# A change to a kernel

A Trainium2 kernel in raw Bass. Each change is traced through the code before it is run; then its result is given, and at the end why.

## The inputs

From the reference program:

~~~python
kernel_name = 'mk_hybrid_d1_jaxref_r8_8713a9'
~~~

The reference program's inputs, by name, type and shape:

~~~text
L0_attn_a_x: float32 [8, 256, 128]
L0_attn_a_Wq: float32 [128, 128]
L0_attn_a_bq: float32 [128]
L0_attn_a_Wk: float32 [128, 128]
L0_attn_a_bk: float32 [128]
L0_attn_a_Wv: float32 [128, 128]
L0_attn_a_bv: float32 [128]
L0_attn_a_Wo: float32 [128, 128]
L0_attn_a_bo: float32 [128]
L0_attn_b_W_K: float32 [16, 64, 128]
L0_attn_b_W_Q: float32 [16, 64, 128]
L0_attn_b_W_V: float32 [16, 64, 128]
L0_attn_b_W_O: float32 [128, 1024]
L0_ffn_centroids: float32 [8, 128]
L0_ffn_ln_g: float32 [8, 128]
L0_ffn_ln_b: float32 [8, 128]
L0_ffn_w1: float32 [8, 512, 128]
L0_ffn_b1: float32 [8, 512]
L0_ffn_w2: float32 [8, 128, 512]
L0_ffn_b2: float32 [8, 128]
~~~

## The kernel

This version passes the check below. Parts that the changes do not touch are left out, as marked.

~~~python
from contextlib import ExitStack
import concourse.bass as bass
from concourse import mybir
F32 = mybir.dt.float32
BF16 = mybir.dt.bfloat16
I32 = mybir.dt.int32
ALU = mybir.AluOpType
ACT = mybir.ActivationFunctionType
AX = mybir.AxisListType
P = 128
NB = 8
L = 256
T = L // P
NT = NB * T
D = 128
EPS = 1e-5
HA = 16
DHA = D // HA
OFFS = ((64, 32, 16, 8, 4, 2, 1, 0), (128, 64, 32, 16, 8, 4, 2, 1, 0))
ISCALE_A = float(DHA) ** -0.5
NU = NT // 4
UL = 4 * P
W_A = P + L
SLOTS = 10
CHUNK = 2 * NB * P
PRODS = 3
PAIRED = (((0, 0), (2, 0), (4, 0), (6, 0)), ((1, 0), (3, 0), (5, 0), (7, 0), (0, 1)))
ROUNDS = NB // 2
NR = T * ROUNDS
RP = 3
HB = 16
DHB = 64
NPAIR = HB // 2
STEPS = NPAIR // 2
RELOAD = ((0, 1), (1, 4), (4, 6), (6, 8))
RING = 4
BLOCKS = 3
MASKED = -1e30
NE = 8
F = 512
FC = F // P
NTOK = NB * L
NSLOT = (NTOK + NE * (P - 1)) // P
NDYN = NSLOT - NE
JMAX = NTOK // P - 1
GT = 4
NG = NT // GT
ROW = 2 * D + 2
WP = F + FC + 2
XR, WR, YR = 8, 4, 4
XS_AT = WR * WP + XR * ROW + 2 * F
SKIP = 4096.0
C_ID, C_BEFORE, C_CAUSAL, C_FIRST, C_UPTO = 0, 128, 256, 384, 392
C_SLOT = C_UPTO + NE * NE
C_NEXT = C_SLOT + NDYN
C_FULL = C_NEXT + NDYN
C_TOKEN = C_FULL + JMAX
C_PART = C_TOKEN + NT
C_REGION = C_PART + 1
C_COLS = C_REGION + GT * NE
def constants():
# ... lines 62 to 76 left out
    c[:, C_REGION:C_REGION + GT * NE] = np.tile(NTOK * e, GT)
    return c
def selections():
    import numpy as np
    r = np.arange(P)
    to = np.zeros((P, 2, 2 * HA), np.float32)
    for i in range(2):
        to[:, i, i * HA:(i + 1) * HA] = r[:, None] // DHA == np.arange(HA)[None]
    back = np.zeros((P, ROUNDS, P), np.float32)
    for k in range(ROUNDS):
        back[:, k] = (r[:, None] % 64 // HA == k) & (r[:, None] % HA == r[None] // DHA)
    return np.concatenate([to.reshape(P, -1), back.reshape(P, -1)], axis=1)
def view(tile, offset, dims, rows=P):
    step = tile[:].ap[0][0]
    return bass.AP(tile, offset, [[step, rows]] + [list(d) for d in dims])
class Own:
    def __init__(self, eng, sem, per):
        self.eng, self.sem, self.per, self.n = eng, sem, per, 0
    def turn(self, b):
        assert self.n in (0, self.per)
        self.base, self.n = b * self.per, 0
    def after(self, ins):
        self.n += 1
        assert self.n <= self.per
        ins.then_inc(self.sem, 1)
        self.eng.wait_ge(self.sem, self.base + self.n)
def need(eng, sem, n):
    if not isinstance(n, int) or n > 0:
        eng.wait_ge(sem, n)
def hybrid_layer(nc, x_in, w_a, wo_a, b_a, bo_a, w_b, wo_b, cent, w1, w2, b2, sel_in, const, out):
    ctx = ExitStack()
    with ctx:
        def sb(name, shape, dt=F32):
            return ctx.enter_context(nc.sbuf_tensor(name, shape, dt))
        def sem(name):
            return ctx.enter_context(nc.semaphore(name))
        def sems(prefix, names):
            return [sem(prefix + n) for n in names.split()]
        ps = ctx.enter_context(nc.psum_tensor("ps", [P, 8 * 512], F32))
        wide = ps
        bank = [ps[:, (5 + i) * 512:(6 + i) * 512] for i in range(3)]
        cst = sb("cst", [P, C_COLS])
# ... lines 119 to 147 left out
        before = sb("before", [P, P], BF16)
# ... lines 149 to 160 left out
        pack = sb("pack", [P, NT * ROW])
# ... lines 162 to 194 left out
        xs_dram = nc.dram_tensor("sorted_in", (NE * NTOK, ROW), F32, kind="Internal").ap()
        x_dram = nc.dram_tensor("after_ffn", (NTOK, D), F32, kind="Internal").ap()
# ... lines 197 to 222 left out
        def loaded(tile, engine, limit):
            return nc.values_load_multi_w_load_instructions(
                tile[0:1, :], engines=[engine], min_val=0, max_val=limit,
                skip_runtime_bounds_check_because="clamped on the chip to this range")[1]
        def landed(k, s, ring, total=NSLOT):
            return 16 * (k * ((total - 1 - s % ring) // ring + 1) + s // ring)
        def wait_all(eng, sem_list, k, total):
            for i, sm in enumerate(sem_list):
                eng.wait_ge(sm, landed(k + 1, i, len(sem_list), total))
        def w1_of(s):
            return (wps, s * WP) if s < NE else (wring[(s - NE) % WR], 0)
# ... lines 234 to 240 left out
        def at(b, j):
            return (b + j // STEPS, j % STEPS)
        def nth(n):
            return n[0] * STEPS + n[1]
        def ok(n):
            return not isinstance(n[0], int) or 0 <= n[0] < NB
        def all_steps(step, lead, tail):
            for i in range(-lead, NB * STEPS + tail):
                step(*at(0, i))
        def group_at(n):
            return divmod(nth(n) - 2 * STEPS - 1, 2 * STEPS)
        def place_of(k, p):
            return p if k == 0 else p % GT // 2 * NB + p // GT * 2 + p % 2
        def p_at(n, x, hh, t):
            return ((n[1] % 2 * 2 + x) * 2 + hh) * BLOCKS * P + t * P
        def m_at(n, x):
            return (n[1] % 2 * 2 + x) * 2 * T
        def some(b):
            return not isinstance(b, int) or 0 <= b < NB
        def least(b, n):
            return b if not isinstance(b, int) else min(b, n)
        def batch_at(place):
            return place % ROUNDS * 2 + place // ROUNDS
        def score_at(t, s):
            return s * P if t == 0 else 4 * 512 - (len(OFFS[1]) - s) * P
        def rest(t):
            return len(OFFS[t])
        def window(t, b, off):
            return b * W_A + P + t * P - off
        def e_bank(i):
            return (4, 6, 2)[i % 3] * 512
        def o_bank(r):
            return r // 2 % 2 * 512
        @block.sync
        def _(sp):
            xv = x_in.rearrange("b (t p) d -> t p b d", p=P)
            xr = xres[:].rearrange("p (n d) -> p n d", d=D)
            def load_x(i):
                sp.dma_start(xr[:, 4 * i:4 * i + 4, :], xv[i // 2][:, i % 2 * 4:i % 2 * 4 + 4, :]).then_inc(in_x[i], 16)
            load_x(0)
            sp.dma_start(cst[:], const).then_inc(in_c, 16)
            load_x(1)
            sp.dma_start(wa[:], w_a).then_inc(in_a, 16)
# ... lines 284 to 295 left out
            sp.dma_start(xs_dram.rearrange("(p n r) d -> p n (r d)", p=P, r=8),
                         view(zero, 0, [[0, NE * NTOK // P // 8], [1, 8 * ROW]])).then_inc(filled, 16)
            def slots(k):
                def load(s):
                    need(sp, f_ys, k * NSLOT + max(s - XR + 1, 0))
                    src = xs_dram[s * NTOK:s * NTOK + P, :] if s < NE else xs_dram[bass.ds(at_r[s - NE], P), :]
                    sp.dma_start(xs[s % XR][:], src).then_inc(f_ld[s % XR], 16)
                def load_w(d):
                    need(sp, f_y, k * NSLOT + (NE + d - WR + 1 if d >= WR else 0))
                    sp.dma_start(wring[d % WR][:], w1[:, bass.ds(at_w[d], WP)]).then_inc(f_wl[d % WR], 16)
                sp.wait_ge(f_sent, (k + 1) * NT * 16)
# ... lines 307 to 328 left out
        def _(pool):
# ... lines 330 to 334 left out
            pool.wait_ge(zeroed, 1)
            for u in range(NU):
                pool.wait_ge(a_ve, u + 1)
                nc.gpsimd.tensor_tensor(rstd[:, 4 * u:4 * u + 4], veps[:, 4 * u:4 * u + 4], mhalf[:, 0:4],
                                        ALU.pow).then_inc(a_rs, 1)
            own = Own(pool, own_sum, 1)
            def add_up(r):
                own.turn(r)
                pool.wait_ge(a_pv, 3 * r + 2)
                need(pool, a_sum, r)
                o = r % RP * 2 * SLOTS * P
                own.after(nc.gpsimd.tensor_tensor(view(sum4, 0, [[4 * P, 2], [1, 4 * P]]),
                                                  view(pv, o, [[SLOTS * P, 2], [1, 4 * P]]),
                                                  view(pv, o + 4 * P, [[SLOTS * P, 2], [1, 4 * P]]), ALU.add))
                need(pool, a_y, r - RP + 1)
                nc.gpsimd.tensor_tensor(view(sum2, r % RP * 4 * P, [[2 * P, 2], [1, 2 * P]]),
                                        view(sum4, 0, [[4 * P, 2], [1, 2 * P]]),
                                        view(sum4, 2 * P, [[4 * P, 2], [1, 2 * P]]), ALU.add).then_inc(a_sum, 1)
            for r in range(NR):
                add_up(r)
            def powers(k, g):
                pool.wait_ge(f_ve, k * NG + g + 1)
                c = 2 * g * GT
                nc.gpsimd.tensor_tensor(rr[:, c:c + 2 * GT], vv[:, c:c + 2 * GT], mhalf[:, 0:2 * GT],
                                        ALU.pow).then_inc(f_rs, 1)
            def dispatch(k, g, tiles=range(GT)):
                n = k * NG + g + 1
                pool.wait_ge(f_row, n)
                pool.wait_ge(f_vh, n)
                pool.wait_ge(f_res, n)
                pool.wait_ge(f_al, n)
                for i in tiles:
                    t = g * GT + i
                    nc.gpsimd.indirect_dma_start(
                        out=xs_dram, out_offset=bass.IndirectOffsetOnAxis(ap=row[:, t:t + 1], axis=0),
                        in_=pack[:, t * ROW:(t + 1) * ROW], in_offset=None).then_inc(f_sent, 16)
            def give_back(k, s, place):
                q = s % YR
                pool.wait_ge(f_ys, k * NSLOT + s + 1)
                nc.gpsimd.indirect_dma_start(
                    out=place, out_offset=bass.IndirectOffsetOnAxis(ap=dest[q][:, 0:1], axis=0),
                    in_=ys[q][:], in_offset=None, bounds_check=NTOK - 1, oob_is_err=False).then_inc(f_st[q], 16)
            pool.wait_ge(filled, 16)
            for g in range(NG):
                powers(0, g)
            for g in range(NG):
                dispatch(0, g)
            for s in range(NSLOT):
                give_back(0, s, x_dram)
            def powers_b(q):
                lo, n = RELOAD[q][0], RELOAD[q][1] - RELOAD[q][0]
                pool.wait_ge(n_ve, q + 1)
                nc.gpsimd.tensor_tensor(view(rstd, lo, [[NB, T], [1, n]]), view(veps, lo, [[NB, T], [1, n]]),
                                        view(mhalf, 0, [[n, T], [1, n]]), ALU.pow).then_inc(n_rs, 1)
            def divide(b, j):
                n = (b, j)
                for x in range(2):
                    pool.wait_ge(b_r, 2 * nth(n) + x + 1)
                    for t in range(T):
                        px = view(pb, p_at(n, x, 0, t), [[BLOCKS * P, 2], [1, (t + 1) * P]])
                        last = nc.gpsimd.tensor_tensor(
                            px, px, view(prec, m_at(n, x) + t * 2, [[1, 2], [0, (t + 1) * P]]), ALU.mult)
                    last.then_inc(b_n, 1)
            def step(b, j):
                n = (b, j)
                divide(b, j)
                if n in ((0, 1), (0, 2)):
                    powers_b(j + 1)
                h, d = group_at(n)
                if 0 <= h < NG - 1 and d == 2:
                    powers(1, h)
                if 0 <= h < NG - 1 and d == 7:
                    dispatch(1, h, [0])
                if 1 <= h and d < GT - 1:
                    dispatch(1, h - 1, [d + 1])
            for i in range(XR):
                pool.wait_ge(f_ld[i], landed(1, i, XR))
            powers_b(0)
            powers_b(1)
            all_steps(step, 0, 0)
            dispatch(1, NG - 2)
            powers(1, NG - 1)
            dispatch(1, NG - 1)
            for s in range(NSLOT):
                give_back(1, s, out.rearrange("b l d -> (b l) d"))
        @block.scalar
        def _(act):
            def turned(u):
                act.wait_ge(a_xT, u + 1)
                need(act, a_proj, 3 * (u - 1))
                nc.scalar.copy(xnT[:, u % 2 * UL:(u % 2 + 1) * UL], bank[0]).then_inc(a_xTs, 1)
            def projected(u, i):
                t, b = u // 2, u % 2 * 4
                rows = [[W_A, 4], [1, P]]
                dst = (view(qT, u * UL, [[P, 4], [1, P]]), view(kT, window(t, b, 0), rows),
                       view(vT, window(t, b, 0), rows))[i]
                act.wait_ge(a_proj, 3 * u + i + 1)
                nc.scalar.activation(dst, view(wide, (6, 7, 4)[i] * 512, [[P, 4], [1, P]]), ACT.Identity,
                                     bias=ba[:, i:i + 1]).then_inc(a_qkv, 1)
            def sum_values():
                act.wait_ge(a_qkv, 3 * NU)
                for b in range(NB):
                    v = vT[:, window(0, b, 0):window(0, b, 0) + L]
                    last = nc.scalar.activation(v, v, ACT.Identity, accum_out=vsum[:, b:b + 1])
                last.then_inc(a_vs, 1)
            def exps_a(t):
                act.wait_ge(a_lm, t + 1)
                e, n = t * SLOTS * P, rest(t) * P
                nc.scalar.activation(ex[:, e + n:e + n + P], smax[:, t * P:(t + 1) * P], ACT.Exp, scale=-ISCALE_A)
                nc.scalar.activation(ex[:, e:e + n], ex[:, e:e + n], ACT.Exp, scale=ISCALE_A).then_inc(a_e, 1)
# ... lines 445 to 447 left out
            nc.scalar.copy(region[:], cst[0:1, C_REGION:C_REGION + GT * NE])
            nc.scalar.copy(causal[:], cst[:, C_CAUSAL:C_CAUSAL + P]).then_inc(in_r, 1)
            turned(0)
            act.wait_ge(in_a, 5 * 16)
            act.wait_ge(zeroed, 1)
            for u in range(NU):
                projected(u, 0)
                projected(u, 1)
                if u + 1 < NU:
                    turned(u + 1)
                projected(u, 2)
            sum_values()
            for t in range(T):
                exps_a(t)
            def residual(k, g):
                n = k * NG + g + 1
                act.wait_ge(f_cf, n)
                for t in range(g * GT, (g + 1) * GT):
                    x = place_of(k, t) * D
                    last = nc.scalar.activation(pack[:, t * ROW + D:t * ROW + 2 * D], xres[:, x:x + D],
                                                ACT.Identity, bias=shift[:, t:t + 1], scale=plus[:, t:t + 1])
                last.then_inc(f_res, 1)
            def turned_v(k, g):
                n = k * NG + g
                act.wait_ge(f_vT, n + 1)
                need(act, f_aff, n)
                nc.scalar.copy(vTt[:], bank[k][:]).then_inc(f_vTs, 1)
            def exps(k, g):
                act.wait_ge(f_am, k * NG + g + 1)
                nc.scalar.activation(ea[:, g * GT:(g + 1) * GT], arg[:, g * GT:(g + 1) * GT],
                                     ACT.Exp).then_inc(f_ea, 1)
            def ffn(k):
                def normed(s):
                    m = k * NSLOT + s
                    tile, c = w1_of(s)
                    act.wait_ge(f_tx, m + 1)
                    need(act, f_h, m - 1)
                    if s >= NE:
                        act.wait_ge(f_wl[(s - NE) % WR], landed(k, s - NE, WR, NDYN) + 16)
                    nc.scalar.activation(xsT[s % 2][:], turned_ps[s % 2][:, 0:P], ACT.Identity,
                                         bias=tile[:, c + F + FC + 1:c + F + FC + 2],
                                         scale=tile[:, c + F + FC:c + F + FC + 1]).then_inc(f_xs, 1)
                def hidden(s):
                    m = k * NSLOT + s
                    tile, b = w1_of(s)
                    act.wait_ge(f_h, m + 1)
                    need(act, f_y, m - 1)
                    for c in (0, 1):
                        last = nc.scalar.activation(hT[s % 2][:, c * P:(c + 1) * P],
                                                    hid_act[s % 2][:, c * P:(c + 1) * P], ACT.Relu,
                                                    bias=tile[:, b + F + c:b + F + c + 1])
                    last.then_inc(f_ha, 1)
                normed(0)
                normed(1)
                for s in range(NSLOT):
                    hidden(s)
                    if s + 2 < NSLOT:
                        normed(s + 2)
            for g in range(NG + 1):
                if g < NG:
                    residual(0, g)
                    turned_v(0, g)
                if g > 0:
                    exps(0, g - 1)
            act.wait_ge(in_f, 4 * 16)
            ffn(0)
            def exp_b(n, x):
                act.wait_ge(b_mx, 2 * nth(n) + x + 1)
                for hh in range(2):
                    for t in range(T):
                        o, m = p_at(n, x, hh, t), m_at(n, x) + t * 2 + hh
                        c = (2 * x + hh) * 512 + t * P
                        last = nc.scalar.activation(pb[:, o:o + (t + 1) * P], wide[:, c:c + (t + 1) * P], ACT.Exp,
                                                    bias=nmax[:, m:m + 1], accum_out=psum[:, m:m + 1])
                last.then_inc(b_e, 1)
            def copy_p(n, x, hh):
                act.wait_ge(b_t, 4 * nth(n) + 2 * x + 2 - hh)
                need(act, b_pv, nth(n))
                c = (2 * x + hh) * BLOCKS * P
                nc.scalar.copy(pT[:, c:c + BLOCKS * P], bank[hh][:, 0:BLOCKS * P]).then_inc(b_pa, 1)
            def step(b, j):
                n, n1 = (b, j), at(b, j + 1)
# ... lines 530 to 539 left out
                if 0 <= h < NG - 1 and d == 3:
                    turned_v(1, h)
                    residual(1, h)
                if 0 <= h < NG - 1 and d == 5:
                    exps(1, h)
            act.wait_ge(f_sent, NT * 16)
            all_steps(step, 1, 0)
            residual(1, NG - 1)
            turned_v(1, NG - 1)
            exps(1, NG - 1)
            ffn(1)
        @block.tensor
        def _(pe):
            def turn_xn(u):
                pe.wait_ge(a_xn, u + 1)
                need(pe, a_xTs, u)
                for i in range(4):
                    c = u % 2 * UL + i * D
                    last = nc.tensor.transpose(bank[0][:, i * P:(i + 1) * P], xn[:, c:c + D], ident)
                last.then_inc(a_xT, 1)
            def project(u):
                pe.wait_ge(a_xTs, u + 1)
                for i, dst in enumerate((bank[1], bank[2], jb)):
                    need(pe, a_qkv, 3 * (u - 1) + i + 1)
                    nc.tensor.matmul(dst, wa[:, i * D:(i + 1) * D], xnT[:, u % 2 * UL:(u % 2 + 1) * UL], start=True,
                                     stop=True).then_inc(a_proj, 1)
# ... lines 566 to 577 left out
            def z_at(t):
                return wide[:, t * 512:t * 512 + P]
            def total(t):
                n, e = rest(t), t * SLOTS * P
                pe.wait_ge(a_df, t + 1)
                for s in range(n):
                    last = nc.tensor.matmul(z_at(t), ident, ex[:, e + s * P:e + (s + 1) * P], start=s == 0,
                                            stop=s == n - 1)
                last.then_inc(a_z, 1)
            def expand(i):
# ... lines 588 to 600 left out
                last.then_inc(a_ex, 1)
            def out_a(r):
                t, k = r // ROUNDS, r % ROUNDS
                pe.wait_ge(a_sum, r + 1)
                pe.wait_ge(a_pv, 3 * r + 3)
                if k % 2 == 0:
                    need(pe, a_x, r // 2 - 1)
                    nc.tensor.matmul(wide[:, o_bank(r):o_bank(r) + 512], view(cst, C_ID, [[0, P]], rows=1),
                                     view(bo_r, 0, [[0, 4], [1, D]], rows=1), start=True, stop=False,
                                     skip_group_check=True)
                for j in range(2):
                    o = o_bank(r) + (2 * k + j) % 4 * P
                    q = (r % RP * 2 + j) * 2 * P
                    slots = [sum2[:, q + s * P:q + (s + 1) * P] for s in range(2)]
                    for s in range(8, rest(t) + 1):
                        c = (r % RP * 2 + j) * SLOTS * P + s * P
                        slots.append(pv[:, c:c + P])
                    for i, slot in enumerate(slots):
                        last = nc.tensor.matmul(wide[:, o:o + P], slot, woa[:],
                                                start=False, stop=i == len(slots) - 1,
                                                skip_group_check=True)
                last.then_inc(a_y, 1)
# ... lines 623 to 625 left out
            pe.wait_ge(in_a, 5 * 16)
            for u in range(NU):
                project(u)
                if u + 2 < NU:
                    turn_xn(u + 2)
            for c in range(len(PAIRED[0])):
                score(0, c)
            for c in range(len(PAIRED[1])):
                if c == 3:
                    total(0)
                if c == len(PAIRED[1]) - 1:
                    pe.wait_ge(a_lm, 1)
                score(1, c)
            pe.wait_ge(a_qkv, 3 * NU)
            for i in range(3 * NR):
                expand(i)
                if i >= 8 and i % 3 == 2:
                    out_a((i - 8) // 3)
                if i == 8:
                    total(1)
            out_a(NR - 2)
            out_a(NR - 1)
            def turn_v(k, g):
                pe.wait_ge(f_vh, k * NG + g + 1)
                need(pe, f_vTs, k * NG + g)
                for i in range(GT):
                    t = g * GT + i
                    last = nc.tensor.transpose(bank[k][:, i * P:(i + 1) * P], pack[:, t * ROW:t * ROW + D], ident)
                last.then_inc(f_vT, 1)
            def affinity(k, g):
                pe.wait_ge(f_vTs, k * NG + g + 1)
                for i in range(GT):
                    c = aff_at[k][g] + i * NE
                    last = nc.tensor.matmul(wide[:, c:c + NE], vTt[:, i * P:(i + 1) * P], cent_s[:], start=True, stop=True)
                last.then_inc(f_aff, 1)
            def rank(k, g):
                pe.wait_ge(f_oh, k * NG + g + 1)
                need(pe, f_hs, k * NG + g)
                need(pe, f_row, k * NG + g - 1)
                c = g * GT * NE
                to, at = wide, rank_at[k][g]
                nc.tensor.matmul(to[:, at:at + GT * NE], before[:], onehot[:, c:c + GT * NE], start=True,
                                 stop=False, skip_group_check=True)
                for i in range(GT - 1):
                    nc.tensor.matmul(view(to, at + (i + 1) * NE, [[NE, GT - 1 - i], [1, NE]]), ones_bf[:],
                                     view(onehot, c + i * NE, [[0, GT - 1 - i], [1, NE]]), start=False, stop=False,
                                     skip_group_check=True)
                for h in range(g):
                    nc.tensor.matmul(view(to, at, [[NE, GT], [1, NE]]), ones_bf[:],
                                     view(hsum, h * NE, [[0, GT], [1, NE]]), start=False, stop=False,
                                     skip_group_check=True)
                nc.tensor.matmul(to[:, at:at + GT * NE], ones_bf[0:1, :], region[:], start=False, stop=True,
                                 skip_group_check=True).then_inc(f_rank, 1)
            def totals(k):
                pe.wait_ge(f_hs, (k + 1) * NG)
                for h in range(NG):
                    last = nc.tensor.matmul(wide[:, total_at:total_at + NE], ones_bf[:],
                                            hsum[:, h * NE:(h + 1) * NE], start=h == 0, stop=h == NG - 1)
                last.then_inc(f_total, 1)
            def ffn(k):
                def turn_x(s):
                    m = k * NSLOT + s
                    pe.wait_ge(f_ld[s % XR], landed(k, s, XR) + 16)
                    need(pe, f_xs, m - 1)
                    nc.tensor.transpose(turned_ps[s % 2][:, 0:P], xs[s % XR][:, 0:D],
                                        ident).then_inc(f_tx, 1)
                def hidden(s):
                    m = k * NSLOT + s
                    tile, b = w1_of(s)
                    pe.wait_ge(f_xs, m + 1)
                    need(pe, f_ha, m - 1)
                    need(pe, f_hv, m - 1)
                    for c in range(FC):
                        last = nc.tensor.matmul((hid_act, hid_dve)[c // 2][s % 2][:, c % 2 * P:(c % 2 + 1) * P],
                                                tile[:, b + c * P:b + (c + 1) * P], xsT[s % 2][:], start=True,
                                                stop=True)
                    last.then_inc(f_h, 1)
                def output(s):
                    m = k * NSLOT + s
                    pe.wait_ge(f_ha, m + 1)
                    pe.wait_ge(f_hv, m + 1)
                    need(pe, f_ys, m - 1)
                    for c in range(FC):
                        w = w2s[:, s * F + c * D:s * F + (c + 1) * D] if s < NE else \
                            w2s[:, bass.ds(at_e[s - NE] + c * D, D)]
                        last = nc.tensor.matmul(wide[:, s % 2 * 512:s % 2 * 512 + D], hT[s % 2][:, c * P:(c + 1) * P], w,
                                                start=c == 0, stop=c == FC - 1)
                    last.then_inc(f_y, 1)
                turn_x(0)
                turn_x(1)
                for s in range(NSLOT):
                    hidden(s)
                    if s + 2 < NSLOT:
                        turn_x(s + 2)
                    if s > 0:
                        if s - 1 == NE - 2:
                            pe.wait_ge(f_tab, k + 1)
                            at_e = loaded(own_w2, mybir.EngineType.PE, (NE - 1) * F)
                        output(s - 1)
                output(NSLOT - 1)
            pe.wait_ge(a_x, NU)
            pe.wait_ge(in_r, 1)
            pe.wait_ge(in_f, 4 * 16)
            for g in range(NG + 1):
                if g < NG:
                    turn_v(0, g)
                if g > 0:
                    rank(0, g - 1)
                if g < NG:
                    affinity(0, g)
            totals(0)
            ffn(0)
            def turn_xb(b):
                pe.wait_ge(b_xn, b + 1)
                need(pe, b_pa, 3 * STEPS * b - 6)
                for t in range(T):
                    last = nc.tensor.transpose(bank[1][:, t * P:(t + 1) * P], xn[:, t * D:(t + 1) * D], ident)
                last.then_inc(b_xT, 1)
            def project_qk(n, x):
                need(pe, b_qk, 2 * nth(n) + x)
                if n[1] == 0:
                    pe.wait_ge(b_xTs, n[0] + 1)
                for i in range(2):
                    c = i * HB * DHB + (2 * n[1] + x) * P
                    last = nc.tensor.matmul(jb[:, i * L:(i + 1) * L], wb[:, c:c + P], xnT[:, 0:L], start=True, stop=True)
                last.then_inc(b_j, 1)
            def project_v(n, b, i):
                need(pe, b_z, nth(n))
                need(pe, b_v, nth(n) + 2)
                c = 2 * HB * DHB + i // 2 * 512
                nc.tensor.matmul(bank[2][:], xnT[:, i % 2 * P:(i % 2 + 1) * P], wb[:, c:c + 512], start=True,
                                 stop=True).then_inc(b_vp, 1)
            def out_proj_b(n):
                need(pe, b_z, nth(n))
                if ok(n):
                    pe.wait_ge(b_pd, nth(n) + 1)
                for t in range(T):
                    for p in range(NPAIR):
                        last = nc.tensor.matmul(bank[0][:, t * P:(t + 1) * P], zT[:, p * L + t * P:p * L + (t + 1) * P],
                                                wob[:, p * D:(p + 1) * D], start=p == 0, stop=p == NPAIR - 1)
                last.then_inc(b_o, 1)
            def scores_b(n, x):
                pe.wait_ge(b_qk, 2 * nth(n) + x + 1)
                need(pe, b_e, 2 * nth(n) + x - 1)
                r = (n[1] % 2 * 2 + x) * 2 * L
                for t in range(T):
                    for hh in range(2):
                        rows = slice(hh * DHB, (hh + 1) * DHB)
                        c = (2 * x + hh) * 512 + t * P
                        nc.tensor.matmul(wide[:, c:c + (t + 1) * P], qk[rows, r + t * P:r + (t + 1) * P],
                                         qk[rows, r + L:r + L + (t + 1) * P],
                                         start=t == 0, stop=False, skip_group_check=True)
            def mask_b(x):
                for hh in range(2):
                    last = nc.tensor.matmul(view(wide, (2 * x + hh) * 512, [[2 * P, 2], [1, P]]), id_bf[:],
                                            view(causal, 0, [[0, 2], [1, P]]), start=False, stop=True,
                                            skip_group_check=True)
                last.then_inc(b_s, 1)
# ... lines 784 to 866 left out
        def _(dve):
            def xtile(b, t):
                return xres[:, bass.ds((t * NB + b) * D, D)]
            def statistics(tiles, cols, done):
                for t in tiles:
                    last = nc.vector.bn_stats(stat[:, t * 6:(t + 1) * 6], xres[:, t * D:(t + 1) * D])
                lno.after(last)
                for t in tiles:
                    last = nc.vector.bn_aggr(mv[:, t * 2:(t + 1) * 2], stat[:, t * 6:(t + 1) * 6])
                lno.after(last)
                lo = tiles[0]
                nc.vector.tensor_scalar(view(veps, lo, cols), view(mv, 2 * lo + 1, [[2 * d, n] for d, n in cols]), EPS,
                                        None, ALU.add).then_inc(done, 1)
            lno = Own(dve, own_ln, 100)
            lno.turn(0)
            def norm_a(u):
                dve.wait_ge(a_rs, u + 1)
                need(dve, a_xT, u - 1)
                for i in range(4):
                    n = 4 * u + i
                    c = u % 2 * UL + i * D
                    last = nc.vector.tensor_scalar(xn[:, c:c + D], xres[:, n * D:(n + 1) * D], mv[:, 2 * n:2 * n + 1],
                                                   rstd[:, n:n + 1], ALU.subtract, ALU.mult)
                last.then_inc(a_xn, 1)
# ... lines 891 to 906 left out
            def less_max(t):
                n = rest(t)
                dve.wait_ge(a_s, (len(PAIRED[0]), len(PAIRED[0]) + len(PAIRED[1]))[t])
                m = smax[:, t * P:(t + 1) * P]
                smo.after(nc.vector.tensor_reduce(m, view(wide, score_at(t, 0), [[1, P], [P, n]]), AX.X, ALU.max))
                smo.after(nc.vector.tensor_scalar(m, m, 0.0, None, ALU.max))
                nc.vector.tensor_tensor(view(ex, t * SLOTS * P, [[P, n], [1, P]]),
                                        view(wide, score_at(t, 0), [[P, n], [1, P]]),
                                        view(smax, t * P, [[0, n], [1, P]]), ALU.subtract).then_inc(a_lm, 1)
            def differences(t):
                n, e = rest(t), t * SLOTS * P
                dve.wait_ge(a_e, t + 1)
                all_e = view(ex, e, [[P, n], [1, P]])
                nc.vector.tensor_tensor(all_e, all_e, view(ex, e + n * P, [[0, n], [1, P]]),
                                        ALU.subtract).then_inc(a_df, 1)
            def weights(t):
                n, e = rest(t), t * SLOTS * P
                dve.wait_ge(a_z, t + 1)
                e0 = ex[:, e + n * P:e + (n + 1) * P]
                smo.after(nc.vector.scalar_tensor_tensor(zall[:], e0, float(L), wide[:, t * 512:t * 512 + P], ALU.mult,
                                                         ALU.add))
                smo.after(nc.vector.reciprocal(zinv[:], zall[:]))
                w = view(ex, e, [[P, n + 1], [1, P]])
                nc.vector.tensor_tensor(w, w, view(zinv, 0, [[0, n + 1], [1, P]]), ALU.mult).then_inc(a_w, 1)
            def weigh_values(i):
                r, c = i // 3, i % 3
                t, k = r // ROUNDS, r % ROUNDS
                dve.wait_ge(a_ex, i + 1)
                if c == 0:
                    need(dve, a_y, r - RP + 1)
                for s in (4 * c, 4 * c + 2) if c < 2 else range(8, rest(t) + 1):
                    o, w = r % RP * 2 * SLOTS * P + s * P, e_bank(i) + (s - 4 * c) * P
                    if c < 2:
                        off = OFFS[t][s]
                        last = nc.vector.tensor_tensor(view(pv, o, [[SLOTS * P, 2], [P, 2], [1, P]]),
                                                       view(wide, w, [[512, 2], [P, 2], [1, P]]),
                                                       view(vT, window(t, 2 * k, off),
                                                            [[W_A, 2], [off - OFFS[t][s + 1], 2], [1, P]]), ALU.mult)
                    else:
                        v = view(vsum, 2 * k, [[1, 2], [0, P]]) if s == rest(t) else \
                            view(vT, window(t, 2 * k, OFFS[t][s]), [[W_A, 2], [1, P]])
                        last = nc.vector.tensor_tensor(view(pv, o, [[SLOTS * P, 2], [1, P]]),
                                                       view(wide, w, [[512, 2], [1, P]]), v, ALU.mult)
                last.then_inc(a_pv, 1)
            def residual_a(u):
                r = 2 * u + 1
                dve.wait_ge(a_y, r + 1)
                xu = xres[:, u * UL:(u + 1) * UL]
                nc.vector.tensor_tensor(xu, xu, wide[:, o_bank(r):o_bank(r) + UL], ALU.add).then_inc(a_x, 1)
            def quarter(u):
                dve.wait_ge(in_x[u], 16)
                statistics(range(4 * u, 4 * u + 4), [[1, 4]], a_ve)
            quarter(0)
            for u in range(NU):
                if u + 1 < NU:
                    quarter(u + 1)
                norm_a(u)
            for c in range(4):
                products(0, c)
            products(1, 0)
            products(1, 1)
            less_max(0)
            products(1, 2)
            differences(0)
            products(1, 3)
            products(1, 4)
            weights(0)
            less_max(1)
            dve.wait_ge(a_qkv, 3 * NU)
            dve.wait_ge(a_vs, 1)
            for r in range(NR):
                for c in range(3):
                    weigh_values(3 * r + c)
                if r == 1:
                    differences(1)
                if r == 2:
                    weights(1)
                if r in (3, 5, 7):
                    residual_a((r - 3) // 2)
            fo = Own(dve, own_f, 1000)
            fo.turn(0)
            def experts_of(tile, lo, n):
                return tile[:, lo * NE:(lo + n) * NE].rearrange("p (t e) -> p t e", e=NE)
            def means(k, g):
                lo = g * GT
                for t in range(lo, lo + GT):
                    x = place_of(k, t) * D
                    last = nc.vector.bn_stats(stat[:, t * 6:(t + 1) * 6], xres[:, x:x + D])
                fo.after(last)
                for t in range(lo, lo + GT):
                    last = nc.vector.bn_aggr(fmv[:, t * 2:(t + 1) * 2], stat[:, t * 6:(t + 1) * 6])
                fo.after(last)
            def spread(g):
                lo = g * GT
                var = view(fmv, 2 * lo + 1, [[2, GT]])
                one, two = vv[:, 2 * lo:2 * lo + GT], vv[:, 2 * lo + GT:2 * lo + 2 * GT]
                fo.after(nc.vector.tensor_scalar(one, var, EPS, None, ALU.add))
                fo.after(nc.vector.reciprocal(rv[:, lo:lo + GT], one))
                fo.after(nc.vector.tensor_tensor(var2[:, lo:lo + GT], var, rv[:, lo:lo + GT], ALU.mult))
                nc.vector.tensor_scalar(two, var2[:, lo:lo + GT], EPS, None, ALU.add).then_inc(f_ve, 1)
            def norm(k, g):
                lo = g * GT
                own = slice(lo, lo + GT)
                r1, r2 = rr[:, 2 * lo:2 * lo + GT], rr[:, 2 * lo + GT:2 * lo + 2 * GT]
                dve.wait_ge(f_rs, k * NG + g + 1)
                nc.vector.tensor_tensor(both[:, own], r1, r2, ALU.mult)
                nc.vector.tensor_scalar(plus[:, own], r1, 1.0, None, ALU.add)
                fo.after(nc.vector.scalar_tensor_tensor(shift[:, own], view(fmv, 2 * lo, [[2, GT]]), -1.0, r1,
                                                        ALU.mult, ALU.mult))
                nc.vector.tensor_tensor(root2[:, own], vv[:, 2 * lo + GT:2 * lo + 2 * GT], r2,
                                        ALU.mult).then_inc(f_cf, 1)
                for t in range(lo, lo + GT):
                    x = place_of(k, t) * D
                    last = nc.vector.tensor_scalar(pack[:, t * ROW:t * ROW + D], xres[:, x:x + D],
                                                   fmv[:, 2 * t:2 * t + 1], both[:, t:t + 1], ALU.subtract, ALU.mult)
                last.then_inc(f_vh, 1)
            def choose(k, g):
                lo = g * GT
                own = slice(lo, lo + GT)
                dve.wait_ge(f_aff, k * NG + g + 1)
                aff = view(wide, aff_at[k][g], [[NE, GT], [1, NE]])
                fo.after(nc.vector.tensor_reduce(amax[:, own], aff, AX.X, ALU.max))
                fo.after(nc.vector.tensor_tensor(experts_of(pick, lo, GT), aff, view(amax, lo, [[1, GT], [0, NE]]),
                                                 ALU.is_equal))
                fo.after(nc.vector.tensor_tensor(experts_of(pick2, lo, GT), experts_of(pick, lo, GT),
                                                 view(cst, C_FIRST, [[0, GT], [1, NE]]), ALU.mult))
                fo.after(nc.vector.tensor_reduce(pmax[:, own], experts_of(pick2, lo, GT), AX.X, ALU.max))
                nc.vector.tensor_tensor(experts_of(onehot, lo, GT), experts_of(pick2, lo, GT),
                                        view(pmax, lo, [[1, GT], [0, NE]]), ALU.is_equal).then_inc(f_oh, 1)
            def count(k, g):
                lo = g * GT
                own = slice(lo, lo + GT)
                dve.wait_ge(f_oh, k * NG + g + 1)
                with nc.allow_low_precision(reason="counts of at most GT, exact in bfloat16"):
                    nc.vector.tensor_reduce(hsum[:, g * NE:(g + 1) * NE], view(onehot, lo * NE, [[1, NE], [NE, GT]]),
                                            AX.X, ALU.add).then_inc(f_hs, 1)
                fo.after(nc.vector.scalar_tensor_tensor(arg[:, own], amax[:, own], -1.0, root2[:, own],
                                                        ALU.mult, ALU.mult))
                nc.vector.tensor_scalar(arg[:, own], arg[:, own], 80.0, None, ALU.min).then_inc(f_am, 1)
            def place(k, g):
                lo = g * GT
                own = slice(lo, lo + GT)
                dve.wait_ge(f_rank, k * NG + g + 1)
                fo.after(nc.vector.tensor_tensor(experts_of(pick, lo, GT), view(wide, rank_at[k][g], [[NE, GT], [1, NE]]),
                                                 experts_of(onehot, lo, GT), ALU.mult))
                fo.after(nc.vector.tensor_reduce(row_f[:, own], experts_of(pick, lo, GT), AX.X, ALU.add))
                nc.vector.tensor_copy(row[:, own], row_f[:, own]).then_inc(f_row, 1)
                dve.wait_ge(f_ea, k * NG + g + 1)
                fo.after(nc.vector.tensor_scalar(pmax[:, own], ea[:, own], 1.0, None, ALU.add))
                nc.vector.reciprocal(view(pack, lo * ROW + 2 * D, [[ROW, GT]]), pmax[:, own]).then_inc(f_al, 1)
            def tables(k):
                dve.wait_ge(f_total, k + 1)
# ... lines 1059 to 1070 left out
                fo.after(nc.vector.tensor_tensor(pa, view(end, 0, [[0, NDYN], [1, NE]]),
                                                 view(cst, C_SLOT, [[1, NDYN], [0, NE]]), ALU.is_le))
                fo.after(nc.vector.tensor_reduce(owner_f[:], pa, AX.X, ALU.add))
                nc.vector.tensor_scalar(own_wp[:], owner_f[:], float(NE - 1), float(WP), ALU.min, ALU.mult)
# ... lines 1075 to 1077 left out
                fo.after(nc.vector.tensor_reduce(first_f[:], pa2, AX.X, ALU.add))
                fo.after(nc.vector.tensor_tensor(first_f[:], first_f[:], cst[:, C_NEXT:C_NEXT + NDYN], ALU.add))
                nc.vector.tensor_scalar(first_r[:], first_f[:], float(NE * NTOK - P), None,
                                        ALU.min).then_inc(f_tab, 1)
                nc.vector.tensor_scalar(skip[:, 0:NE], total_s[:], cst[:, C_PART:C_PART + 1], SKIP, ALU.is_le,
                                        ALU.mult)
                nc.vector.tensor_tensor(step_v[:, 0:NE - 1], total_s[:, 1:NE], total_s[:, 0:NE - 1], ALU.subtract)
# ... lines 1085 to 1089 left out
                fo.after(nc.vector.scalar_tensor_tensor(valid[:], valid[:], total_s[:, 0:1],
                                                        cst[:, C_NEXT:C_NEXT + NDYN], ALU.add, ALU.subtract))
                fo.after(nc.vector.tensor_scalar(skip[:, NE:], valid[:], cst[:, C_PART:C_PART + 1], SKIP, ALU.is_le,
                                                 ALU.mult))
            def ffn(k):
                def before_y(s):
                    q = s % YR
                    dve.wait_ge(f_ld[s % XR], landed(k, s, XR) + 16)
                    need(dve, f_st[q], landed(k, s, YR))
                    t = xs[s % XR]
                    b2e = b2s[:, s * D:(s + 1) * D] if s < NE else b2s[:, bass.ds(at_e[s - NE] // FC, D)]
                    nc.vector.tensor_tensor(dest[q][:], t[:, 2 * D + 1:ROW], skip[:, s:s + 1], ALU.max)
                    fo.after(nc.vector.scalar_tensor_tensor(t[:, D:2 * D], b2e, t[:, 2 * D:2 * D + 1], t[:, D:2 * D],
                                                            ALU.mult, ALU.add))
                def hidden(s):
                    m = k * NSLOT + s
                    tile, b = w1_of(s)
                    dve.wait_ge(f_h, m + 1)
                    need(dve, f_y, m - 1)
                    for c in (2, 3):
                        last = nc.vector.tensor_scalar(hT[s % 2][:, c * P:(c + 1) * P],
                                                       hid_dve[s % 2][:, (c - 2) * P:(c - 1) * P],
                                                       tile[:, b + F + c:b + F + c + 1], 0.0, ALU.add, ALU.max)
                    last.then_inc(f_hv, 1)
                def finish(s):
                    dve.wait_ge(f_y, k * NSLOT + s + 1)
                    t = xs[s % XR]
                    nc.vector.scalar_tensor_tensor(ys[s % YR][:], wide[:, s % 2 * 512:s % 2 * 512 + D],
                                                   t[:, 2 * D:2 * D + 1], t[:, D:2 * D], ALU.mult,
                                                   ALU.add).then_inc(f_ys, 1)
                for s in range(NSLOT):
                    if s == NE:
                        at_e = loaded(own_w2, mybir.EngineType.DVE, (NE - 1) * F)
                    before_y(s)
                    hidden(s)
                    if s > 0:
                        finish(s - 1)
                finish(NSLOT - 1)
            nc.vector.tensor_copy(view(pack, 2 * D + 1, [[ROW, NT]]), cst[:, C_TOKEN:C_TOKEN + NT])
            dve.wait_ge(a_x, NU - 1)
            for g in range(2):
                means(0, g)
                spread(g)
            residual_a(NU - 1)
            norm(0, 0)
            means(0, 2)
            spread(2)
            norm(0, 1)
            choose(0, 0)
            count(0, 0)
            dve.wait_ge(a_x, NU)
            means(0, 3)
            spread(3)
            place(0, 0)
            norm(0, 2)
            choose(0, 1)
            count(0, 1)
            place(0, 1)
            norm(0, 3)
            choose(0, 2)
            count(0, 2)
            place(0, 2)
            choose(0, 3)
            count(0, 3)
            place(0, 3)
            tables(0)
            ffn(0)
            dve.wait_ge(in_b, 2 * 16)
            nc.vector.tensor_scalar(wb[:, 0:HB * DHB], wb[:, 0:HB * DHB], float(DHB) ** -0.5, None,
                                    ALU.mult).then_inc(b_w, 1)
            def statistics_b(q):
                lo, hi = RELOAD[q]
                dve.wait_ge(in_x[q], 48)
                statistics([t * NB + b for t in range(T) for b in range(lo, hi)], [[NB, T], [1, hi - lo]], n_ve)
            def norm_b(b):
                need(dve, b_xT, b)
                dve.wait_ge(n_rs, 1 if b == 0 else 2 if b < 4 else 3 if b < 6 else 4)
                for t in range(T):
                    last = nc.vector.tensor_scalar(xn[:, t * D:(t + 1) * D], xtile(b, t),
                                                   mv[:, bass.ds((t * NB + b) * 2, 1)],
                                                   rstd[:, bass.ds(t * NB + b, 1)], ALU.subtract, ALU.mult)
                last.then_inc(b_xn, 1)
            def copy_v(n, i):
                dve.wait_ge(b_vp, nth(n) + 3)
                c = (i % 2 * HB + i // 2 * 8) * DHB
                nc.vector.tensor_copy(vb[:, c:c + 8 * DHB], bank[2][:]).then_inc(b_v, 1)
            def copy_xT(b):
                dve.wait_ge(b_xT, b + 1)
                nc.vector.tensor_copy(xnT[:, 0:L], bank[1][:, 0:L]).then_inc(b_xTs, 1)
            def copy_qk(n, x):
                r = (n[1] % 2 * 2 + x) * 2 * L
                dve.wait_ge(b_j, 2 * nth(n) + x + 1)
                nc.vector.tensor_copy(qk[:, r:r + 2 * L], jb).then_inc(b_qk, 1)
            def copy_z(n):
                dve.wait_ge(b_pv, nth(n) + 1)
                c = 2 * n[1] * L
                nc.vector.tensor_copy(zT[:, c:c + 2 * L], bank[2][:]).then_inc(b_z, 1)
            def copy_p(n):
                dve.wait_ge(b_t, 4 * nth(n) + 4)
                nc.vector.tensor_copy(pT[:, 2 * BLOCKS * P:3 * BLOCKS * P], bank[0][:, 0:BLOCKS * P]).then_inc(b_pd, 1)
            def max_b(n, x):
                dve.wait_ge(b_s, 2 * nth(n) + x + 1)
                for t in range(T):
                    m = m_at(n, x) + t * 2
                    last = nc.vector.tensor_reduce(nmax[:, m:m + 2],
                                                   view(wide, x * 1024 + t * P, [[512, 2], [1, (t + 1) * P]]),
                                                   AX.X, ALU.max, negate=True)
                last.then_inc(b_mx, 1)
            def invert(n, x):
                dve.wait_ge(b_e, 2 * nth(n) + x + 1)
                m = m_at(n, x)
                nc.vector.reciprocal(prec[:, m:m + 2 * T], psum[:, m:m + 2 * T]).then_inc(b_r, 1)
            def residual_b(b):
                dve.wait_ge(b_o, b + 1)
                xb = bass.AP(xres, b * D, [[NT * D, P], [NB * D, T], [1, D]])
                nc.vector.tensor_tensor(xb, xb, view(wide, 5 * 512, [[D, T], [1, D]]), ALU.add).then_inc(b_x, 1)
# ... lines 1206 to 1263 left out
def kernel(**inputs):
# ... lines 1265 to 1286 left out
    for name, v in laid.items():
        v = np.ascontiguousarray(v)
        arrays["in_" + name] = v
        args.append(nc.dram_tensor("in_" + name, v.shape, mybir.dt.from_np(v.dtype), kind="ExternalInput").ap())
    args.append(nc.dram_tensor("out_0", (NB, L, D), F32, kind="ExternalOutput").ap())
# ... lines 1292 to 1294 left out
~~~

## The check

Each version is built for the chip and then run in the instruction-level simulator with its race detector on. The run must end, and the outputs must be finite and agree with the reference within bounds. A version can fail by a data race, a semaphore race, a deadlock, NaN or inf, wrong values, a read of memory that it has not written, or a refusal by the build. The simulator fills memory that was never written with NaN and refuses most reads of bytes that still belong to an earlier tile.

## Change 1, to the kernel above

~~~diff
--- before.py
+++ after.py
@@ -350,8 +350,6 @@
                 nc.gpsimd.tensor_tensor(view(sum2, r % RP * 4 * P, [[2 * P, 2], [1, 2 * P]]),
                                         view(sum4, 0, [[4 * P, 2], [1, 2 * P]]),
                                         view(sum4, 2 * P, [[4 * P, 2], [1, 2 * P]]), ALU.add).then_inc(a_sum, 1)
-            for r in range(NR):
-                add_up(r)
             def powers(k, g):
                 pool.wait_ge(f_ve, k * NG + g + 1)
                 c = 2 * g * GT
@@ -374,11 +372,19 @@
                 nc.gpsimd.indirect_dma_start(
                     out=place, out_offset=bass.IndirectOffsetOnAxis(ap=dest[q][:, 0:1], axis=0),
                     in_=ys[q][:], in_offset=None, bounds_check=NTOK - 1, oob_is_err=False).then_inc(f_st[q], 16)
+            for r in range(NR):
+                add_up(r)
+                if r == NR - 2:
+                    powers(0, 0)
+            powers(0, 1)
+            powers(0, 2)
             pool.wait_ge(filled, 16)
-            for g in range(NG):
-                powers(0, g)
-            for g in range(NG):
-                dispatch(0, g)
+            dispatch(0, 0)
+            dispatch(0, 1, [0, 1])
+            powers(0, 3)
+            dispatch(0, 1, [2, 3])
+            dispatch(0, 2)
+            dispatch(0, 3)
             for s in range(NSLOT):
                 give_back(0, s, x_dram)
             def powers_b(q):
@@ -644,7 +650,6 @@
                 if i == 8:
                     total(1)
             out_a(NR - 2)
-            out_a(NR - 1)
             def turn_v(k, g):
                 pe.wait_ge(f_vh, k * NG + g + 1)
                 need(pe, f_vTs, k * NG + g)
@@ -723,16 +728,22 @@
                             at_e = loaded(own_w2, mybir.EngineType.PE, (NE - 1) * F)
                         output(s - 1)
                 output(NSLOT - 1)
-            pe.wait_ge(a_x, NU)
+            turn_v(0, 0)
+            out_a(NR - 1)
             pe.wait_ge(in_r, 1)
             pe.wait_ge(in_f, 4 * 16)
-            for g in range(NG + 1):
-                if g < NG:
-                    turn_v(0, g)
-                if g > 0:
-                    rank(0, g - 1)
-                if g < NG:
-                    affinity(0, g)
+            affinity(0, 0)
+            turn_v(0, 1)
+            rank(0, 0)
+            affinity(0, 1)
+            turn_v(0, 2)
+            rank(0, 1)
+            affinity(0, 2)
+            rank(0, 2)
+            turn_v(0, 3)
+            affinity(0, 3)
+            rank(0, 3)
+            pe.wait_ge(a_x, NU)
             totals(0)
             ffn(0)
             def turn_xb(b):
@@ -974,15 +985,6 @@
             less_max(1)
             dve.wait_ge(a_qkv, 3 * NU)
             dve.wait_ge(a_vs, 1)
-            for r in range(NR):
-                for c in range(3):
-                    weigh_values(3 * r + c)
-                if r == 1:
-                    differences(1)
-                if r == 2:
-                    weights(1)
-                if r in (3, 5, 7):
-                    residual_a((r - 3) // 2)
             fo = Own(dve, own_f, 1000)
             fo.turn(0)
             def experts_of(tile, lo, n):
@@ -1125,30 +1127,44 @@
                     if s > 0:
                         finish(s - 1)
                 finish(NSLOT - 1)
-            nc.vector.tensor_copy(view(pack, 2 * D + 1, [[ROW, NT]]), cst[:, C_TOKEN:C_TOKEN + NT])
-            dve.wait_ge(a_x, NU - 1)
-            for g in range(2):
-                means(0, g)
-                spread(g)
-            residual_a(NU - 1)
+            for r in range(NR):
+                for c in range(3):
+                    weigh_values(3 * r + c)
+                if r == 1:
+                    differences(1)
+                if r == 2:
+                    weights(1)
+                if r in (3, 5, 7):
+                    residual_a((r - 3) // 2)
+                if r == 4:
+                    dve.wait_ge(a_x, 1)
+                    means(0, 0)
+                    spread(0)
+                if r == 6:
+                    dve.wait_ge(a_x, 2)
+                    means(0, 1)
+                    spread(1)
             norm(0, 0)
+            dve.wait_ge(a_x, 3)
             means(0, 2)
             spread(2)
+            nc.vector.tensor_copy(view(pack, 2 * D + 1, [[ROW, NT]]), cst[:, C_TOKEN:C_TOKEN + NT])
             norm(0, 1)
             choose(0, 0)
             count(0, 0)
-            dve.wait_ge(a_x, NU)
-            means(0, 3)
-            spread(3)
+            residual_a(NU - 1)
             place(0, 0)
             norm(0, 2)
             choose(0, 1)
             count(0, 1)
             place(0, 1)
-            norm(0, 3)
+            dve.wait_ge(a_x, NU)
+            means(0, 3)
+            spread(3)
             choose(0, 2)
             count(0, 2)
             place(0, 2)
+            norm(0, 3)
             choose(0, 3)
             count(0, 3)
             place(0, 3)
~~~

### Trace

1. The hunks, in order.
 - Hunk 1 (pool): removes the `add_up` loop from before `powers`.
 - Hunk 2 (pool): re-adds it after `give_back`, with `powers(0, 0)` at r == NR - 2, then `powers(0, 1)`, `powers(0, 2)`, the `filled` wait, and dispatches with `powers(0, 3)` inside tile group 1. Touches `rr`, `f_rs`, `f_sent`.
 - Hunk 3 (PE): drops `out_a(NR - 1)` from its place after `out_a(NR - 2)`.
 - Hunk 4 (PE): `turn_v(0, 0)` now precedes `out_a(NR - 1)`. The wait `a_x >= NU` moves to just before `totals(0)`. The loop of turn/rank/affinity is written out, with `rank(0, 2)` before `turn_v(0, 3)`. Touches bank 5 and the `aff_at` and `rank_at` columns.
 - Hunk 5 (DVE): removes the `weigh_values` loop.
 - Hunk 6 (DVE): re-adds it after the `ffn` definition, with `means`/`spread` for groups 0 and 1 at r == 4 and r == 6. Moves the token copy, `residual_a(3)`, group 3's `means`/`spread`, and `norm(0, 3)`, which now follows `place(0, 2)`.
 - No hunk touches the scalar engine.

2. Constants: T = 2, NB = 8, NT = 16, NU = 4, ROUNDS = 4, NR = 8, GT = 4, NG = 4.

3. DVE weigh loop. Does the wait inside it have its producer behind it? At r = 3, `residual_a(0)` waits `a_y >= 2` and increments `a_x` to 1. At r = 4, `dve.wait_ge(a_x, 1)` is met by that earlier instruction, and `means(0, 0)` reads xres tiles 0 to 3, exactly the unit just updated. At r = 5, `residual_a(1)` needs `a_y >= 4`, and r = 6 waits for `a_x` 2. At r = 7, `residual_a(2)` needs `a_y >= 6`. PE issues `out_a((i - 8) // 3)` for i = 8, 11, ..., 23, so out_a(0) to out_a(5) come inside the expand loop, and out_a(5) follows expand(23). DVE has consumed index 23 by then. Closed.

4. Pool. `add_up(6)` waits `a_pv >= 20`, then `powers(0, 0)` waits `f_ve >= 1`, given by `spread(0)` at r == 4, ahead of weigh_values(15). `add_up(7)` follows and waits `a_pv >= 23`. DVE reaches that without needing `f_rs`, since `norm(0, 0)` comes after the loop. `powers(0, 2)` waits `f_ve >= 3`; its `spread(2)` needs `a_x` 3, which `residual_a(2)` gives. None of these waits depends on later pool work. Closed.

5. `turn_v(0, 0)` ahead of `out_a(7)`: can it overwrite bank 5 while DVE still reads it? `bank[0]` is columns 5*512 onward. `e_bank(21)` is bank 4, and `weigh_values(21)` reads banks 4 and 5 through `[512, 2]`. The wait `a_pv >= 24` now comes later, in `out_a(7)`. But `turn_v(0, 0)` waits `f_vh >= 1`, posted by the last instruction of `norm(0, 0)`, issued on DVE after all 24 `weigh_values`. The Trainium skill gives VectorE a strict FIFO queue and says that after each DVE op the next one does not start until the pipe empties, except that an op not held starts earlier. The kernel's own idiom of one increment on the last of several DVE writes rests on the same order, and waits on `own_f` between `spread` and `means` also stand between. No failure shown.

6. `out_a(7)` after `turn_v(0, 0)`: does it wait on anything that needs later PE work? It waits `a_sum >= 8` and `a_pv >= 24`, both reached from steps 3 and 4. k = 3 is odd, so no bank is started again. It adds to bank 1 (`o_bank(7)` = 512) behind out_a(6). `residual_a(3)` now sits on DVE after `count(0, 0)` and waits `a_y >= 8`. PE issues out_a(7) before affinity(0, 0), so the order agrees. Closed.

7. Could early affinity or rank writes meet `residual_a(3)`'s read of bank 1? The values of `aff_at` and `rank_at` are in left-out lines. Nothing is concluded.

8. Group 0 and 1 handshakes with the scalar engine, whose printed loop is:
 `for g in range(NG + 1): if g < NG: residual(0, g); turned_v(0, g)`, then `if g > 0: exps(0, g - 1)`.
 So its queue is residual 0, turned_v 0, residual 1, turned_v 1, exps 0, residual 2, turned_v 2, exps 1, residual 3, turned_v 3, exps 2, and then exps 3.
 `place(0, 0)` waits `f_ea >= 1`, from exps 0, behind residual 1 (`f_cf >= 2`, `norm(0, 1)`, issued earlier on DVE) and turned_v 1 (`f_vT >= 2`, PE `turn_v(0, 1)` after affinity(0, 0)). Met.
 `place(0, 1)` waits `f_ea >= 2`, from exps 1, behind residual 2 (`f_cf >= 3`, `norm(0, 2)`, earlier on DVE) and turned_v 2 (PE issues turn_v(0, 2) after affinity(0, 1)). Met.

9. Group 2: does the same hold? DVE now issues `choose(0, 2)`, `count(0, 2)`, `place(0, 2)`, `norm(0, 3)`. PE's `affinity(0, 2)` and `rank(0, 2)` precede `turn_v(0, 3)`, so `f_rank >= 3` is met and `f_row` becomes 3. Then `place(0, 2)` executes `dve.wait_ge(f_ea, k * NG + g + 1)`, that is `f_ea >= 3`.
 The third increment of `f_ea` is exps 2, queued on the scalar engine behind residual 3. `residual(0, 3)` begins with `act.wait_ge(f_cf, n)`, n = 4. The fourth `f_cf` increment is in `norm(0, 3)`, on `root2`, and that call stands after `place(0, 2)` on the DVE queue.
 So DVE waits for `f_ea` 3, the scalar engine waits for `f_cf` 4 before it can issue the exponential, and DVE cannot reach the instruction that raises it. Before the change, `norm(0, 3)` came ahead of `choose(0, 2)`, so the cycle was absent.

10. Is there another source for either semaphore? `f_cf` is incremented only in `norm`, `f_ea` only in `exps`; every k = 1 call lies later, beyond `ffn(0)` on both engines. The cycle has no exit and no timing in it.

11. Remaining places. PE blocks at `turn_v(0, 3)` on `f_vh >= 4`. Pool blocks at `dispatch(0, 2)` on `f_al >= 3`; its `powers(0, 3)` is already served by `spread(3)`, which precedes `choose(0, 2)`. The token copy into `pack` column 2D+1 precedes `place(0, 0)`, whose `f_row` and `f_al` gate `dispatch(0, 0)`, so it is ordered. These add no earlier failure.

12. Weighing. The cycle between `place(0, 2)` and `residual(0, 3)` is certain on every schedule and lies wholly in printed lines. A bank clash from the unseen offsets of step 7 is only possible, not shown. The forecast is that the run stops in a deadlock between the vector and scalar engines during the first feed-forward's routing.

Verdict before the run: it deadlocks (chance of passing: 3 in 100).

### Result

The version deadlocked.

~~~text
DeadlockException: Deadlock detected!
simulate(): machine quiescent with 21 timeline(s) still parked — deadlock:
  core 0 I-1245: parked on SemWait { wait: SyncWait { sync_type: semaphore, id: 136, ant_name: Some("f_cf"), wait_mode: sem_ge_imm, wait_value: Some(4), wait_reg: None }, receive_overhead_ns: 8 }
  core 0 I-2636: parked on SemWait { wait: SyncWait { sync_type: semaphore, id: 137, ant_name: Some("f_vh"), wait_mode: sem_ge_imm, wait_value: Some(4), wait_reg: None }, receive_overhead_ns: 12 }
  core 0 I-644: parked on SemWait { wait: SyncWait { sync_type: semaphore, id: 145, ant_name: Some("f_al"), wait_mode: sem_ge_imm, wait_value: Some(3), wait_reg: None }, receive_overhead_ns: 8 }
  core 0 I-6622: parked on SemWait { wait: SyncWait { sync_type: semaphore, id: 144, ant_name: Some("f_ea"), wait_mode: sem_ge_imm, wait_value: Some(3), wait_reg: None }, receive_overhead_ns: 7 }
[cut]
~~~

## Trying a fix

Step 9 found this fault: the wait for `f_ea` 3 is `place(0, 2)`, that for `f_cf` 4 is `residual(0, 3)`; `f_vh` 4 and `f_al` 3 follow, as in step 11. `norm(0, 3)` must precede `place(0, 2)`; after `count(0, 2)` it still stands later than before.

~~~diff
--- before.py
+++ after.py
@@ -1164,6 +1164,6 @@
             choose(0, 2)
             count(0, 2)
+            norm(0, 3)
             place(0, 2)
-            norm(0, 3)
             choose(0, 3)
             count(0, 3)
~~~

`norm(0, 3)` needs only `f_rs` 4; `powers(0, 3)` gives it after `spread(3)` and `dispatch(0, 1, [0, 1])`, whose gates `place(0, 1)` has already met. Then residual 3, `turn_v(0, 3)` and turned_v 3 can run, and exps 2 raises `f_ea` to 3. The remaining risk is the left-out `aff_at` and `rank_at`: if they lie in bank 1, early writes could meet `residual_a(3)`, a second fault that the deadlock could have hidden. Chance of passing: 82 in 100.

The patched version passed the check.

The pass confirms that `norm(0, 3)` ahead of `place(0, 2)` cures the cycle; the patched version was not run on a chip. It gives up that late place: the third `f_row` increment now stands behind the wait for `f_rs` 4. By the printed code, `norm(0, 3)` could also stand inside the call `place(0, 2)`, between that increment and the `f_ea` wait, so "must precede `place(0, 2)`" is too strict; that order was not run. "whose gates `place(0, 1)` has already met" is too wide: that call raises `f_row` and `f_al`; `f_vh` 2 and `f_res` 2 come from `norm(0, 1)` and `residual(0, 1)`.

## Why change 1 failed

The rule comes from the code: each engine meets its waits in the order of its own queue, so an increment that stands behind a blocked wait cannot come. The scalar loop is the same in the passing kernel, where `norm(0, 3)` ahead of `place(0, 2)` kept this cycle out.

A chip would hang too (not run): the Trainium skill's PSUM page makes the scalar and vector queues strict FIFO, and its page on hangs lists unsatisfiable semaphore waits as a cause.

The trace in hindsight. The forecast before the run was right, and by the real cause. Step 9 decided it, and step 11 placed the PE and pool waits correctly.

Step 5 is false in "waits on `own_f` between `spread` and `means` also stand between": `means(0, 1)` and `spread(1)` run at r == 6, before `weigh_values(21)`, and `means(0, 2)` follows `norm(0, 0)`. The `own_f` wait that does stand between is the one on `shift` inside `norm(0, 0)`; the step's conclusion holds.

Step 3 relied on the left-out body of `expand`. Step 7 left the `aff_at` and `rank_at` columns open; the patched version leaves them as they were, so its pass closes that doubt for the simulator only.

To carry over. When a call that raises a semaphore is moved later on one engine, list the other engine's queue up to the increment that the calls now ahead of it wait for, and look for a wait there on the moved call, directly or through a third engine, as turned_v 3 waits for `norm(0, 3)` through `turn_v(0, 3)` on PE.
